# A change to a kernel

A Trainium2 kernel in Tile for eight cores. Each change is traced through the code before it is run; then its result is given, and at the end why.

## The reference

~~~python
import numpy as np
import jax
import jax.numpy as jnp
def _softmax(x, axis=-1):
    return jax.nn.softmax(x, axis=axis)
def _gelu(x):
    return jax.nn.gelu(x, approximate=True)
def _silu(x):
    return jax.nn.silu(x)
def _sigmoid(x):
    return jax.nn.sigmoid(x)
def _layernorm(x, axis=-1, eps=1e-05):
    m = jnp.mean(x, axis=axis, keepdims=True)
    v = jnp.var(x, axis=axis, keepdims=True)
    return (x - m) / jnp.sqrt(v + eps)
def _scatter_add(tgt, idx, src, axis=0):
    return tgt.at[idx].add(src)
def _segment_sum(src, seg, n):
    return jax.ops.segment_sum(src, seg, n)
kernel_name = 'mk_seq_postln_d1_jaxref_r4_426656'
def setup_float32(seed: int=0):
    np.random.seed(seed)
    _w = jnp.asarray
    def _L0_attn_setup():
        import jax, jax.numpy as jnp
        import numpy as np
        from jax import lax
        H = 16
        MB = 16
        LR = 1.0
        ROPE_BASE = 10000.0
        LN_EPS = 1e-05
        def _rotate_half(u):
            u1, u2 = jnp.split(u, 2, axis=-1)
            return jnp.concatenate([-u2, u1], axis=-1)
        key = jax.random.key(0)
        ks = jax.random.split(key, 4)
        B, S, D = (4, 1024, 512)
        x = jax.random.normal(ks[0], (B, S, D), dtype=jnp.float32)
        scale = 1.0 / np.sqrt(D)
        Wk = jax.random.normal(ks[1], (D, D), dtype=jnp.float32) * scale
        Wv = jax.random.normal(ks[2], (D, D), dtype=jnp.float32) * scale
        Wo = jax.random.normal(ks[3], (D, D), dtype=jnp.float32) * scale
        ln_gamma = jnp.ones((D,), dtype=jnp.float32)
        ln_beta = jnp.zeros((D,), dtype=jnp.float32)
        return {'x': x, 'Wk': Wk, 'Wv': Wv, 'Wo': Wo, 'ln_gamma': ln_gamma, 'ln_beta': ln_beta}
    _L0_attn_in = _L0_attn_setup()
    def _L0_ffn_setup():
        import jax, jax.numpy as jnp
        import numpy as np
        H = 512
        E = 8
        TOPK = 2
        I_MOE = 256
        I_SH = 1024
        def _silu_and_mul(gu):
            g, u = jnp.split(gu, 2, axis=-1)
            return jax.nn.silu(g) * u
        key = jax.random.key(0)
        ks = jax.random.split(key, 6)
        s = lambda *sh: 1.0 / np.sqrt(sh[-2])
        hidden_states = jax.random.normal(ks[0], (2, 256, H), dtype=jnp.float32)
        w_gate = jax.random.normal(ks[1], (H, E), dtype=jnp.float32) * (1.0 / np.sqrt(H))
        w_gate_up = jax.random.normal(ks[2], (E, H, 2 * I_MOE), dtype=jnp.float32) * (1.0 / np.sqrt(H))
        w_down = jax.random.normal(ks[3], (E, I_MOE, H), dtype=jnp.float32) * (1.0 / np.sqrt(I_MOE))
        w_sh_gate_up = jax.random.normal(ks[4], (H, 2 * I_SH), dtype=jnp.float32) * (1.0 / np.sqrt(H))
        w_sh_down = jax.random.normal(ks[5], (I_SH, H), dtype=jnp.float32) * (1.0 / np.sqrt(I_SH))
        return {'hidden_states': hidden_states, 'w_gate': w_gate, 'w_gate_up': w_gate_up, 'w_down': w_down, 'w_sh_gate_up': w_sh_gate_up, 'w_sh_down': w_sh_down}
    _L0_ffn_in = _L0_ffn_setup()
    _d = {'L0_attn_x': _L0_attn_in['x'], 'L0_attn_Wk': _L0_attn_in['Wk'], 'L0_attn_Wv': _L0_attn_in['Wv'], 'L0_attn_Wo': _L0_attn_in['Wo'], 'L0_attn_ln_gamma': _L0_attn_in['ln_gamma'], 'L0_attn_ln_beta': _L0_attn_in['ln_beta'], 'L0_ffn_w_gate': _L0_ffn_in['w_gate'], 'L0_ffn_w_gate_up': _L0_ffn_in['w_gate_up'], 'L0_ffn_w_down': _L0_ffn_in['w_down'], 'L0_ffn_w_sh_gate_up': _L0_ffn_in['w_sh_gate_up'], 'L0_ffn_w_sh_down': _L0_ffn_in['w_sh_down']}
    _x0 = _d['L0_attn_x']
    _d['L0_attn_x'] = jax.random.normal(jax.random.fold_in(jax.random.key(0), 1), (4, 512, 512), dtype=_x0.dtype)
    del _x0
    return _d
def reference_float32(L0_attn_x, L0_attn_Wk, L0_attn_Wv, L0_attn_Wo, L0_attn_ln_gamma, L0_attn_ln_beta, L0_ffn_w_gate, L0_ffn_w_gate_up, L0_ffn_w_down, L0_ffn_w_sh_gate_up, L0_ffn_w_sh_down):
    def _L0_attn_ref(x, Wk, Wv, Wo, ln_gamma, ln_beta):
        import jax, jax.numpy as jnp
        import numpy as np
        from jax import lax
        H = 16
        MB = 16
        LR = 1.0
        ROPE_BASE = 10000.0
        LN_EPS = 1e-05
        def _rotate_half(u):
            u1, u2 = jnp.split(u, 2, axis=-1)
            return jnp.concatenate([-u2, u1], axis=-1)
        B, S, Dm = x.shape
        Dh = Dm // H
        k = (x @ Wk.T).reshape(B, S, H, Dh).transpose(0, 2, 1, 3)
        v = (x @ Wv.T).reshape(B, S, H, Dh).transpose(0, 2, 1, 3)
        inv_freq = 1.0 / ROPE_BASE ** (jnp.arange(0, Dh, 2, dtype=jnp.float32) / Dh)
        t = jnp.arange(S, dtype=jnp.float32)
        freqs = t[:, None] * inv_freq[None, :]
        emb = jnp.concatenate([freqs, freqs], axis=-1)
        cos, sin = (jnp.cos(emb), jnp.sin(emb))
        k = k * cos + _rotate_half(k) * sin
        nmb = S // MB
        k_c = k.reshape(B, H, nmb, MB, Dh).transpose(2, 0, 1, 3, 4)
        v_c = v.reshape(B, H, nmb, MB, Dh).transpose(2, 0, 1, 3, 4)
        W0 = jnp.broadcast_to(jnp.eye(Dh, dtype=x.dtype), (B, H, Dh, Dh))
        inv_n = 2.0 / (MB * Dh)
        def step(W, kv):
            kc, vc = kv
            z = jnp.einsum('bhsd,bhde->bhse', kc, W)
            grad = jnp.einsum('bhsd,bhse->bhde', kc, (z - vc) * inv_n)
            return (W - LR * grad, z)
        _, zs = lax.scan(step, W0, (k_c, v_c))
        out = zs.transpose(1, 2, 0, 3, 4).reshape(B, H, S, Dh)
        out = out.transpose(0, 2, 1, 3).reshape(B, S, Dm)
        mu = jnp.mean(out, axis=-1, keepdims=True)
        var = jnp.var(out, axis=-1, keepdims=True)
        out = (out - mu) * lax.rsqrt(var + LN_EPS) * ln_gamma + ln_beta
        return out @ Wo.T
    def _L0_ffn_ref(hidden_states, w_gate, w_gate_up, w_down, w_sh_gate_up, w_sh_down):
        import jax, jax.numpy as jnp
        import numpy as np
        H = 512
        E = 8
        TOPK = 2
        I_MOE = 256
        I_SH = 1024
        def _silu_and_mul(gu):
            g, u = jnp.split(gu, 2, axis=-1)
            return jax.nn.silu(g) * u
        orig_shape = hidden_states.shape
        x = hidden_states.reshape(-1, orig_shape[-1])
        router_logits = x @ w_gate
        probs = jax.nn.softmax(router_logits, axis=-1)
        topk_w, topk_ids = jax.lax.top_k(probs, TOPK)
        topk_w = topk_w / jnp.sum(topk_w, axis=-1, keepdims=True)
        combine = jnp.sum(topk_w[..., None] * jax.nn.one_hot(topk_ids, E, dtype=x.dtype), axis=1)
        gu = jnp.einsum('th,ehf->etf', x, w_gate_up)
        act = _silu_and_mul(gu)
        eo = jnp.einsum('eti,eih->eth', act, w_down)
        routed = jnp.einsum('te,eth->th', combine, eo)
        shared = _silu_and_mul(x @ w_sh_gate_up) @ w_sh_down
        return (routed + shared).reshape(orig_shape)
    x = L0_attn_x
    x = _layernorm(x + _L0_attn_ref(x, L0_attn_Wk, L0_attn_Wv, L0_attn_Wo, L0_attn_ln_gamma, L0_attn_ln_beta), axis=-1)
    x = _layernorm(x + _L0_ffn_ref(x, L0_ffn_w_gate, L0_ffn_w_gate_up, L0_ffn_w_down, L0_ffn_w_sh_gate_up, L0_ffn_w_sh_down), axis=-1)
    return x
_drawn_inputs = setup_float32
def setup_float32(seed=0):
    import zlib
    import numpy as np
    out = dict(_drawn_inputs(seed))
    spreads = {'L0_attn_ln_gamma': (1.0, 0.2), 'L0_attn_ln_beta': (0.0, 0.1)}
    factors = {}
    for name, (base, spread) in spreads.items():
        noise = np.random.default_rng([zlib.crc32(name.encode()), seed]).standard_normal(out[name].shape)
        drawn = base * np.exp(spread * noise) if base else spread * noise
        out[name] = jnp.asarray(drawn.astype(out[name].dtype))
    for name, factor in factors.items():
        out[name] = (out[name] * factor).astype(out[name].dtype)
    return out
def setup_inputs():
    return {k: jnp.asarray(v).astype(jnp.bfloat16) for k, v in setup_float32(0).items()}
def reference(**inputs):
    out = reference_float32(**{k: v.astype(jnp.float32) for k, v in inputs.items()})
    return jax.tree.map(lambda v: v.astype(jnp.bfloat16), out)
~~~

## The kernel

This version passes the check below.

~~~python
import numpy as np
import ml_dtypes
from concourse import mybir, bass
from concourse.libnrt import PhysicalAddress, get_dma_mask_from_physical, logical_to_physical_core_id
BF = mybir.dt.bfloat16
HF = mybir.dt.float16
F32 = mybir.dt.float32
U32 = mybir.dt.uint32
ALU = mybir.AluOpType
ACTF = mybir.ActivationFunctionType
E = mybir.EngineType
ETA = 2.0 / (16 * 32)
EPS = 1e-5
NPRE = 4
WARM = 11
FILL = 10
GRP = [list(range(8))]
def input_shard_spec():
    return {"L0_attn_x": (("core_a", "core_b"), "hbm", None)}
def _tables():
    inv = 1.0 / 10000.0 ** (np.arange(0, 32, 2, dtype=np.float32) / 32)
    t = np.arange(512, dtype=np.float32)
    fr = t[:, None] * inv[None, :]
    emb = np.concatenate([fr, fr], -1)
    cos, sin = np.cos(emb), np.sin(emb)
    sin = np.concatenate([-sin[:, :16], sin[:, 16:]], -1)
    cs = np.stack([cos, sin], 1)
    tab = np.zeros((2, 128, 132), np.float16)
    for half in range(2):
        blk = cs[half * 256:(half + 1) * 256].reshape(2, 128, 2, 32).transpose(1, 0, 2, 3)
        tab[half, :, :128] = blk.reshape(128, 128)
        tab[half, :, 128] = half
    return tab
def kernel(tc, ins, outs):
    nc = tc.nc
    x_d = ins["L0_attn_x"][0]
    tab_d = nc.inline_tensor(_tables(), name="ropetab")
    SP, ACT, DVE, PE, POOL = nc.sync, nc.scalar, nc.vector, nc.tensor, nc.gpsimd
    with tc.tile_pool(name="drm", bufs=1, space=bass.MemoryType.DRAM) as drm, tc.sbuf_pool(name="cst", bufs=1) as cst, tc.sbuf_pool(name="att", bufs=1) as att, \
            tc.sbuf_pool(name="wrk", bufs=2) as wrk, tc.sbuf_pool(name="wts", bufs=1) as wts, \
            tc.psum_pool(name="psA", bufs=1) as psA, \
            tc.manual_schedule(engines={E.PE, E.DVE, E.Activation, E.Pool, E.SP}):
        x_sb = att.tile([128, 2, 512], BF, name="x_sb")
        w_in = {nm: att.tile([128, 4, 512], BF, name=nm) for nm in ("Wk",)}
        ident = cst.tile([128, 128], BF, name="ident_sb")
        ident_h = cst.tile([128, 128], HF, name="ident_h")
        tab = cst.tile([128, 132], HF, name="tab")
        flag = cst.tile([128, 1], F32, name="flag")
        gam = cst.tile([128, 4], BF, name="gam")
        bet = cst.tile([128, 4], BF, name="bet")
        wgate = cst.tile([128, 4, 8], BF, name="wgate")
        for t in range(2):
            SP.dma_start(out=x_sb[:, t], in_=x_d[t * 128:(t + 1) * 128, :])
        def load_w(nm):
            src = ins["L0_attn_" + nm].rearrange("(o p) d -> p o d", p=128)
            SP.dma_start(out=w_in[nm][:, 0:2], in_=src[:, 0:2])
            SP.dma_start(out=w_in[nm][:, 2:4], in_=src[:, 2:4])
        load_w("Wk")
        half = ACT.partition_id() % 2
        ACT.dma_start(out=tab[:], in_=tab_d[bass.ds(half, 1), :, :].rearrange("o p f -> (o p) f"))
        wT = {nm: att.tile([128, 4, 512], BF, name=nm + "T") for nm in ("Wk", "Wv", "Wo")}
        for k in range(4):
            SP.dma_start(out=wT["Wv"][:, k], in_=ins["L0_attn_Wv"][:, k * 128:(k + 1) * 128], transpose=True)
        with nc.allow_non_contiguous_dma(reason="tiny"):
            SP.dma_start(out=gam[:], in_=ins["L0_attn_ln_gamma"].rearrange("(k p) -> p k", p=128))
            SP.dma_start(out=bet[:], in_=ins["L0_attn_ln_beta"].rearrange("(k p) -> p k", p=128))
        SP.dma_start(out=wgate[:], in_=ins["L0_ffn_w_gate"].rearrange("(k p) e -> p k e", p=128))
        for k in range(4):
            SP.dma_start(out=wT["Wo"][:, k], in_=ins["L0_attn_Wo"][:, k * 128:(k + 1) * 128], transpose=True)
        m1 = flag[:]
        gus, dns, wdma = [], [], []
        sgu_d = ins["L0_ffn_w_sh_gate_up"].rearrange("(k p) (u n f) -> p n k u f", p=128, u=2, n=4)
        sdn_d = ins["L0_ffn_w_sh_down"].rearrange("(n k p) h -> p n k h", p=128, k=2)
        gu_d = ins["L0_ffn_w_gate_up"].rearrange("e (k p) (u f) -> p e k u f", p=128, u=2)
        dn_d = ins["L0_ffn_w_down"].rearrange("e (k p) h -> p e k h", p=128)
        for n in range(12):
            gus.append(wts.tile([128, 4, 2, 256], BF, name=f"gu{n}"))
            dns.append(wts.tile([128, 2, 512], BF, name=f"dn{n}"))
        def load_ffn(n):
            g, d = gus[n], dns[n]
            if n < 4:
                for k in range(4):
                    wdma.append(SP.dma_start(out=g[:, k], in_=sgu_d[:, n, k]))
                wdma.append(SP.dma_start(out=d[:], in_=sdn_d[:, n]))
            else:
                wdma.append(SP.dma_start(out=g[:].rearrange("p k u f -> p k (u f)"), in_=gu_d[:, n - 4].rearrange("p k u f -> p k (u f)")))
                wdma.append(SP.dma_start(out=d[:], in_=dn_d[:, n - 4]))
        for n in range(NPRE):
            load_ffn(n)
        ngx = [att.tile([128, 4, 4, 128], HF, name=f"ngx{t}") for t in range(2)]
        qx = [att.tile([128, 16, 4, 32], HF, name=f"qx{t}") for t in range(2)]
        edx = [att.tile([128, 3, 4, 128], HF, name=f"edx{t}") for t in range(2)]
        e6x = att.tile([128, 4, 128], HF, name="e6x")
        fx = att.tile([128, 4, 128], HF, name="fx")
        ux = att.tile([128, 4, 128], HF, name="ux")
        abx = att.tile([128, 4, 8, 128], HF, name="abx")
        winx = att.tile([128, 4, 128], HF, name="winx")
        n256 = cst.tile([128, 4, 128], HF, name="n256")
        mones = cst.tile([128, 128], HF, name="mones")
        idm = cst.tile([128, 128], HF, name="idm")
        pm = cst.tile([128, 2], HF, name="pm")
        pmb = cst.tile([128, 1], BF, name="pmb")
        epsc = cst.tile([128, 1], HF, name="epsc")
        cbd = drm.tile([2, 1024], BF, name="cbd")
        cbT = att.tile([8, 2, 128], BF, name="cbT")
        bg = cst.tile([128, 4, 128], BF, name="bg")
        mhalf = cst.tile([128, 1], F32, name="mhalf")
        gam32 = cst.tile([128, 4], F32, name="gam32")
        dum = cst.tile([128, 1], F32, name="dum")
        warm = att.tile([128, 512], BF, name="warm")
        DVE.memset(warm[:], 0.0)
        ioti = cst.tile([128, 128], F32, name="ioti")
        POOL.iota(ioti[:], pattern=[[1, 128]], base=0, channel_multiplier=-1, allow_small_or_imprecise_dtypes=True)
        DVE.memset(dum[:], 0.0)
        ACT.activation(dum[:], dum[:], ACTF.Silu)
        DVE.memset(mhalf[:], -0.5)
        DVE.tensor_scalar(ident[:], ioti[:], 0.0, None, op0=ALU.is_equal)
        DVE.tensor_copy(ident_h[:], ident[:])
        DVE.memset(ngx[0][:], 0.0)
        DVE.memset(ngx[1][:], 0.0)
        DVE.memset(abx[:, 2], 0.0)
        POOL.memset(edx[0][:], 0.0)
        POOL.memset(edx[1][:], 0.0)
        POOL.memset(qx[0][:], 0.0)
        POOL.tensor_scalar(n256[:], ident_h[:].unsqueeze(1).to_broadcast([128, 4, 128]), -256.0, None, op0=ALU.mult)
        POOL.memset(qx[1][:], 0.0)
        POOL.memset(abx[:, 0:2], 0.0)
        POOL.memset(mones[:], -1.0)
        POOL.memset(pm[:, 0:1], 1.0 / 512)
        POOL.memset(pm[:, 1:2], -1.0 / 512)
        POOL.memset(pmb[:], 1.0 / 512)
        POOL.memset(epsc[:], -EPS / 128)
        POOL.tensor_copy(flag[:], tab[:, 128:129])
        iot = cst.tile([128, 8], F32, name="iot")
        POOL.iota(iot[:], pattern=[[1, 8]], base=0, channel_multiplier=0, allow_small_or_imprecise_dtypes=True)
        om = cst.tile([128, 1], F32, name="om")
        POOL.tensor_scalar(om[:], m1, -1.0, 1.0, op0=ALU.mult, op1=ALU.add)
        POOL.tensor_scalar(idm[:], ident_h[:], om[:], None, op0=ALU.mult)
        rc = att.tile([128, 4, 32], F32, name="rc")
        wo_sb = att.tile([128, 4, 32], F32, name="wo_sb")
        got0 = wts.tile([128, 8, 512], BF, name="got0")
        got1 = wts.tile([128, 2, 8, 256], BF, name="got1")
        yo = att.tile([128, 2, 2, 256], BF, name="yo")
        pools = {"s": psA}
        def bank(nm, dt=F32, tag="s"):
            return pools[tag].tile([128, 512], dt, name=nm, tag=tag, bufs=4)
        def copy(eng, out, in_):
            if eng is ACT:
                return ACT.copy(out, in_)
            return eng.tensor_copy(out, in_)
        def g4(ap, k=4):
            return ap.rearrange("p (k i) -> p k i", k=k)
        def apart(insts):
            for n1, i1 in enumerate(insts):
                for i0 in insts[:n1]:
                    if i0.ins.engine != i1.ins.engine:
                        tc.declare_no_dep(i1.ins, i0.ins, reason="different quadrants")
        p = bank("warmp")
        for i in range(WARM):
            PE.matmul(p[:, 0:256], lhsT=warm[:, 0:128], rhs=warm[:, 0:256], start=True, stop=True)
        xT = att.tile([128, 4, 256], BF, name="xT")
        for t in range(2):
            p = bank(f"xTp{t}", BF)
            for k in range(4):
                PE.transpose(p[:, k * 128:(k + 1) * 128], x_sb[:, t, k * 128:(k + 1) * 128], ident[:])
            copy(DVE if t == 0 else ACT, xT[:, :, t * 128:(t + 1) * 128], g4(p[:]))
        def w_transpose(nm, o, eng):
            p = bank(f"{nm}p{o}", BF, "s")
            for k in range(4):
                PE.transpose(p[:, k * 128:(k + 1) * 128], w_in[nm][:, o, k * 128:(k + 1) * 128], ident[:])
            copy(eng, wT[nm][:, :, o * 128:(o + 1) * 128], g4(p[:]))
        def proj_part(p, nm, t, o):
            for k in range(4):
                PE.matmul(p[:, o * 128:(o + 1) * 128], lhsT=xT[:, k, t * 128:(t + 1) * 128], rhs=wT[nm][:, k, o * 128:(o + 1) * 128], start=(k == 0), stop=(k == 3))
        def proj(nm, t):
            p = bank(f"{nm}ps{t}")
            for k in range(4):
                PE.matmul(p[:], lhsT=xT[:, k, t * 128:(t + 1) * 128], rhs=wT[nm][:, k, :], start=(k == 0), stop=(k == 3))
            return p
        kv = [att.tile([128, 2, 512], HF, name=f"kv{t}") for t in range(2)]
        kT = [att.tile([128, 4, 128], HF, name=f"kT{t}") for t in range(2)]
        def rope(t, src, h0=0, nh=16):
            t1 = wrk.tile([128, 16, 32], HF, name="t1")
            t2 = wrk.tile([128, 16, 2, 16], HF, name="t2")
            cosb = tab[:, t * 64:t * 64 + 32].unsqueeze(1).to_broadcast([128, nh, 32])
            s1 = tab[:, t * 64 + 32:t * 64 + 48].unsqueeze(1).to_broadcast([128, nh, 16])
            s2 = tab[:, t * 64 + 48:t * 64 + 64].unsqueeze(1).to_broadcast([128, nh, 16])
            pv = src.rearrange("p (h a i) -> p h a i", h=nh, a=2)
            DVE.tensor_mul(t2[:, 0:nh, 0], pv[:, :, 1], s1)
            DVE.tensor_mul(t2[:, 0:nh, 1], pv[:, :, 0], s2)
            DVE.tensor_mul(t1[:, 0:nh], src.rearrange("p (h d) -> p h d", h=nh), cosb)
            DVE.tensor_add(kv[t][:, 0, h0 * 32:(h0 + nh) * 32], t1[:, 0:nh].rearrange("p h d -> p (h d)"), t2[:, 0:nh].rearrange("p h a i -> p (h a i)"))
        def kT_tr(t, eng):
            p = bank(f"kTp{t}", HF)
            for g in range(4):
                PE.transpose(p[:, g * 128:(g + 1) * 128], kv[t][:, 0, g * 128:(g + 1) * 128], ident_h[:])
            copy(eng, kT[t][:], g4(p[:]))
        def gram(t):
            gq = gpool.tile([128, 4, 4, 128], F32, name=f"gq{t}", tag="q")
            for g in range(4):
                for j in range(4):
                    kh = kT[t][32 * j:32 * j + 32, g, :]
                    PE.matmul(gq[:, j, g], lhsT=kh, rhs=kh, start=True, stop=True)
            return gq
        def gram_evac(t, gq, engs):
            ii = []
            for a in range(4):
                blk = (slice(32 * a, 32 * a + 16), slice(None), slice(None), slice(32 * a + 16, 32 * a + 32))
                if engs[a] is DVE:
                    ii.append(DVE.tensor_scalar(ngx[t][blk], gq[blk], ETA, None, op0=ALU.mult))
                else:
                    ii.append(ACT.mul(ngx[t][blk], gq[blk], ETA))
            apart(ii)
        gctx = tc.psum_pool(name="psG", bufs=1)
        gpool = gctx.__enter__()
        w_transpose("Wk", 0, DVE)
        w_transpose("Wk", 1, ACT)
        w_transpose("Wk", 2, DVE)
        kraw = wrk.tile([128, 2, 512], HF, name="kraw", bufs=1)
        kp0 = [bank(f"kp0{i}") for i in range(2)]
        def k0_part(o):
            for k in range(4):
                PE.matmul(kp0[o // 2][:, (o % 2) * 128:(o % 2) * 128 + 128], lhsT=xT[:, k, 0:128], rhs=wT["Wk"][:, k, o * 128:(o + 1) * 128], start=(k == 0), stop=(k == 3))
        w_transpose("Wk", 3, DVE)
        k0_part(0)
        k0_part(1)
        ACT.copy(kraw[:, 0, 0:256], kp0[0][:, 0:256])
        rope(0, kraw[:, 0, 0:256], 0, 8)
        k0_part(2)
        k0_part(3)
        ACT.copy(kraw[:, 0, 256:512], kp0[1][:, 0:256])
        rope(0, kraw[:, 0, 256:512], 8, 8)
        kp1 = proj("Wk", 1)
        ACT.copy(kraw[:, 1], kp1[:])
        rope(1, kraw[:, 1])
        bbx = [att.tile([128, 2, 8, 128], HF, name=f"bbx{i}", tag=("Wk", "WkT")[i]) for i in range(2)]
        POOL.memset(bbx[0][:], 0.0)
        POOL.tensor_copy(gam32[:], gam[:])
        vp0 = bank("vp0")
        def v0_part(k):
            PE.matmul(vp0[:], lhsT=xT[:, k, 0:128], rhs=wT["Wv"][:, k, :], start=(k == 0), stop=(k == 3))
        for k in range(3):
            v0_part(k)
        kT_tr(0, ACT)
        v0_part(3)
        gq0 = gram(0)
        ACT.copy(kv[0][:, 1], vp0[:])
        gram_evac(0, gq0, (DVE, DVE, ACT, ACT))
        kT_tr(1, DVE)
        vp1 = bank("vp1")
        def v1_part(k):
            PE.matmul(vp1[:], lhsT=xT[:, k, 128:256], rhs=wT["Wv"][:, k, :], start=(k == 0), stop=(k == 3))
        v1_part(0)
        v1_part(1)
        p_sb = [att.tile([128, 512], HF, name=f"p_sb{t}") for t in range(2)]
        r_sb = [att.tile([128, 512], HF, name=f"r_sb{t}") for t in range(2)]
        def pq(t, evac=True):
            ps = []
            for hh in range(2):
                p = bank(f"pq{t}{hh}")
                for h8 in range(8):
                    h = hh * 8 + h8
                    g, j = divmod(h, 4)
                    PE.matmul(p[:, h8 * 64:(h8 + 1) * 64].rearrange("p (u d) -> p u d", u=2), lhsT=ngx[t][:, j, g, :],
                              rhs=kv[t][:, :, h * 32:(h + 1) * 32], start=True, stop=True)
                ps.append(p)
            if evac:
                pq_out(t, ps)
            return ps
        def pq_out(t, ps, engs=(DVE, ACT)):
            for hh, p in enumerate(ps):
                pv = p[:].rearrange("p (h u d) -> p h u d", u=2, d=32)
                sl = slice(hh * 256, hh * 256 + 256)
                def hd(ap):
                    return ap[:, sl].rearrange("p (h d) -> p h d", d=32)
                if engs[0]:
                    DVE.tensor_sub(hd(p_sb[t]), hd(kv[t][:, 0]), pv[:, :, 0])
                if engs[1]:
                    ACT.copy(hd(r_sb[t]), pv[:, :, 1])
        pq_mm = pq(0, False)
        pq_out(0, pq_mm, (DVE, None))
        gq1 = gram(1)
        v1_part(2)
        v1_part(3)
        gram_evac(1, gq1, (ACT, DVE, DVE, ACT))
        DVE.tensor_copy(bg[:, :, 0:64], bet[:].unsqueeze(2).to_broadcast([128, 4, 64]))
        DVE.tensor_scalar(bg[:, :, 64:128], gam[:].unsqueeze(2).to_broadcast([128, 4, 64]), 1.0 / 512, None, op0=ALU.mult)
        ACT.copy(kv[1][:, 1], vp1[:])
        pq_out(0, pq_mm, (None, ACT))
        gctx.__exit__(None, None, None)
        bctx = tc.psum_pool(name="psB", bufs=1)
        pools["b"] = bctx.__enter__()
        def q_out(t, engs):
            for a in range(4):
                rows = slice(32 * a, 32 * a + 32)
                if engs[a] is None:
                    continue
                engs[a].tensor_sub(qx[t][rows, :, a, :], kv[t][rows, 1, :].rearrange("p (h d) -> p h d", d=32), r_sb[t][rows, :].rearrange("p (h d) -> p h d", d=32))
        def a_mats(t):
            aq = pools["b"].tile([128, 4, 4, 128], F32, name=f"aq{t}", tag="q", bufs=1)
            PE.matmul(aq[:, 0].rearrange("p g i -> p (g i)"), lhsT=ident_h[:], rhs=n256[:].rearrange("p g i -> p (g i)"), start=True, stop=False)
            for a in (1, 2, 3, 0):
                rows = slice(32 * a, 32 * a + 32)
                for g in range(4):
                    gs = slice(g * 128, g * 128 + 128)
                    kk, pp = kv[t][rows, 0, gs], p_sb[t][rows, gs]
                    if a == 0:
                        PE.matmul(aq[:, 0, g], lhsT=kk, rhs=pp, start=False, stop=(g == 3))
                    else:
                        PE.matmul(aq[:, a, g], lhsT=pp, rhs=kk, start=True, stop=True)
            return aq
        def scaled(eng, dst, src, c):
            if eng is ACT:
                return ACT.mul(dst, src, c)
            return eng.tensor_scalar(dst, src, c, None, op0=ALU.mult)
        def quads(dst, src, c, engs):
            ii = []
            for j in range(4):
                q = slice(32 * j, 32 * j + 32)
                ii.append(scaled(engs[j], dst[q, ..., q], src[q, ..., q], c))
            apart(ii)
            return ii
        sa = att.tile([128, 3, 8, 32], HF, name="sa")
        sb = att.tile([128, 4, 8, 32], HF, name="sb")
        bb = att.tile([128, 4, 8, 32], HF, name="bb")
        def a_evac(t, aq, engs, engs0):
            i3 = quads(edx[t][:], aq[:, 1:4], -ETA, engs)
            ii = []
            for j in range(4):
                q = slice(32 * j, 32 * j + 32)
                ii.append(scaled(engs0[j], sa[q, 0, t * 4:t * 4 + 4], aq[q, 0, :, q], -ETA))
            apart(ii)
            for i0 in ii:
                for i1 in i3:
                    if i0.ins.engine != i1.ins.engine:
                        tc.declare_no_dep(i0.ins, i1.ins, reason="different banks")
        bqs = {}
        def b_mats(t):
            p = bank(f"bq{t}", F32, "z" if t else "s")
            for g in range(4):
                for j in range(4):
                    h = g * 4 + j
                    PE.matmul(p[32 * j:32 * j + 32, g * 128:(g + 1) * 128], lhsT=kv[t][:, 0, h * 32:(h + 1) * 32],
                              rhs=qx[t][:, h].rearrange("p a d -> p (a d)"), start=True, stop=True)
            bqs[t] = p
        def b_evac(t):
            v = bqs[t][:].rearrange("p (g a d) -> p a g d", g=4, a=4)
            ACT.mul(sb[:, 0, t * 4:t * 4 + 4], v[:, 0], ETA)
            ACT.mul(bb[:, 1:4, t * 4:t * 4 + 4], v[:, 1:4], ETA)
        def expand(dst, src, engs):
            for j in range(4):
                if engs[j] is None:
                    continue
                copy(engs[j], dst[32 * j:32 * j + 32, ..., 32 * j:32 * j + 32], src[32 * j:32 * j + 32])
        pT = att.tile([128, 4, 256], HF, name="pT")
        def pT_out(t):
            ACT.copy(pT[:, :, t * 128:(t + 1) * 128], g4(pTp[:, t]))
        V4 = (DVE, DVE, DVE, DVE)
        flat = "p g i -> p (g i)"
        def fill(n):
            p = bank("fill")
            for _ in range(n):
                PE.matmul(p[:, 0:256], lhsT=warm[:, 0:128], rhs=warm[:, 0:256], start=True, stop=True)
        aq0 = a_mats(0)
        q_out(0, (POOL, POOL, None, None))
        pq_mm = pq(1, False)
        a_evac(0, aq0, (DVE, ACT, ACT, ACT), (DVE, DVE, ACT, ACT))
        pq_out(1, pq_mm)
        bwp = bank("bw")
        for k in range(4):
            PE.matmul(bwp[:], lhsT=bg[:, k], rhs=wT["Wo"][:, k, :], start=(k == 0), stop=(k == 3))
        q_out(0, (None, None, DVE, DVE))
        q_out(1, (POOL, None, None, None))
        POOL.memset(bbx[1][:], 0.0)
        POOL.memset(abx[:, 3, 0:4], 0.0)
        POOL.memset(winx[:], 0.0)
        aq1 = a_mats(1)
        q_out(1, (None, DVE, None, None))
        b_mats(0)
        a_evac(1, aq1, (DVE, DVE, ACT, ACT), (DVE, ACT, ACT, ACT))
        pTp = pools["s"].tile([128, 2, 512], HF, name="pTp", tag="s", bufs=4)
        for t in range(2):
            for g in range(4):
                PE.transpose(pTp[:, t, g * 128:(g + 1) * 128], p_sb[t][:, g * 128:(g + 1) * 128], ident_h[:])
        fill(3)
        q_out(1, (None, None, DVE, DVE))
        b_evac(0)
        bctx.__exit__(None, None, None)
        bctx = tc.psum_pool(name="psZ", bufs=1)
        pools["z"] = bctx.__enter__()
        woG = att.tile([128, 4, 512], HF, name="woG", tag="Wv")
        xb = att.tile([128, 2, 512], F32, name="xb", tag="Wo")
        bw = wrk.tile([128, 512], HF, name="bw", bufs=1)
        wom = wrk.tile([128, 512], HF, name="wom", bufs=1)
        def scale(k, eng=DVE):
            if eng is ACT:
                ACT.mul(woG[:, k], wT["Wo"][:, k], gam32[:, k:k + 1])
            else:
                eng.tensor_scalar(woG[:, k], wT["Wo"][:, k], gam32[:, k:k + 1], None, op0=ALU.mult)
        def center(k, eng=DVE):
            eng.tensor_sub(woG[:, k], woG[:, k], wom[:])
        xsT = att.tile([128, 4, 256], HF, name="xsT")
        xpT = att.tile([128, 4, 128], HF, name="xpT")
        def xT_mm(t):
            p = bank(f"xsp{t}")
            for g in range(4):
                for a in range(4):
                    c0 = t * 128 + a * 32
                    PE.matmul(p[:, g * 128 + a * 32:g * 128 + a * 32 + 32], lhsT=(ident_h[:] if a == 0 else abx[:, a - 1, t * 4 + g, :]),
                              rhs=pT[:, g, c0:c0 + 32], start=True, stop=True)
            return p
        s4a = att.tile([128, 4, 32], HF, name="s4a")
        a_ps, b_ps = {}, {}
        def cha(s):
            pa = a_ps[s] = bank(f"cha{s}")
            na = 8 if s < 3 else 4
            PE.matmul(pa[:, 0:na * 32], lhsT=ident_h[:], rhs=sa[:, s - 1, 0:na].rearrange(flat), start=True, stop=False)
            for i in range(na):
                PE.matmul(pa[:, i * 32:i * 32 + 32], lhsT=edx[i // 4][:, s - 1, i % 4, :], rhs=sa[:, s - 1, i], start=False, stop=(i == na - 1))
        def a_out(s):
            ACT.copy(sa[:, s], g4(a_ps[s][:, 0:256], 8)) if s < 3 else ACT.copy(s4a[:], g4(a_ps[s][:, 0:128]))
        def chb(s):
            pb = b_ps[s] = bank(f"chb{s}")
            if s > 1:
                PE.matmul(pb[:, 0:256], lhsT=ident_h[:], rhs=bb[:, s].rearrange(flat), start=True, stop=False)
            PE.matmul(pb[:, 0:256], lhsT=ident_h[:], rhs=sb[:, s - 1].rearrange(flat), start=(s == 1), stop=False)
            for i in range(8):
                PE.matmul(pb[:, i * 32:i * 32 + 32], lhsT=edx[i // 4][:, s - 1, i % 4, :], rhs=sb[:, s - 1, i], start=False, stop=(i == 7 and s > 1))
            if s == 1:
                PE.matmul(pb[:, 0:256], lhsT=ident_h[:], rhs=bb[:, s].rearrange(flat), start=False, stop=True)
        def b_out(s):
            ACT.copy(sb[:, s], g4(b_ps[s][:, 0:256], 8))
        p6 = bank("e6t", HF, "z")
        for g in range(4):
            PE.transpose(p6[:, g * 128:(g + 1) * 128], edx[1][:, 1, g], ident_h[:])
        copy(DVE, e6x[:], g4(p6[:]))
        cha(1)
        a_out(1)
        b_mats(1)
        b_evac(1)
        DVE.tensor_copy(wom[:], bwp[:])
        pf = bank("fp", F32, "z")
        PE.matmul(pf[:], lhsT=ident_h[:], rhs=edx[1][:, 2].rearrange(flat), start=True, stop=False)
        PE.matmul(pf[:], lhsT=ident_h[:], rhs=edx[1][:, 1].rearrange(flat), start=False, stop=False)
        for g in range(4):
            PE.matmul(pf[:, g * 128:(g + 1) * 128], lhsT=e6x[:, g, :], rhs=edx[1][:, 2, g, :], start=False, stop=(g == 3))
        expand(abx[:, 1], sa[:, 1], V4)
        expand(abx[:, 0], sa[:, 0], (POOL,) * 4)
        expand(bbx[0][:, 0], sb[:, 0], (POOL,) * 4)
        chb(1)
        pT_out(0)
        copy(DVE, fx[:], g4(pf[:]))
        scale(0)
        b_out(1)
        pT_out(1)
        pu = bank("uup", F32, "z")
        for g in range(4):
            gs = slice(g * 128, g * 128 + 128)
            PE.matmul(pu[:, gs], lhsT=abx[:, 1, 4 + g, :], rhs=ident_h[:], start=(g == 0), stop=False)
        chb(2)
        cha(2)
        for g in range(4):
            gs = slice(g * 128, g * 128 + 128)
            PE.matmul(pu[:, gs], lhsT=abx[:, 1, 4 + g, :], rhs=fx[:, g, :], start=False, stop=(g == 3))
        expand(bbx[0][:, 1], sb[:, 1], V4)
        scale(1)
        b_out(2)
        a_out(2)
        copy(ACT, ux[:], g4(pu[:]))
        chb(3)
        cha(3)
        b_out(3)
        a_out(3)
        expand(abx[:, 2], sa[:, 2], V4)
        px1 = xT_mm(1)
        copy(ACT, xpT[:], g4(px1[:]))
        scale(3, ACT)
        DVE.tensor_copy(bw[0:64], wom[0:64])
        DVE.tensor_copy(bw[64:128], wom[0:64])
        expand(bbx[1][:, 0], sb[:, 2], (POOL, POOL, POOL, None))
        p = bank("wout")
        pv = g4(p[:, 0:128])
        for g in range(4):
            PE.matmul(pv[:, g], lhsT=ux[:, g, :], rhs=s4a[:, g], start=(g == 0), stop=False)
        for g in range(4):
            PE.matmul(pv[:, g], lhsT=ux[:, g, :], rhs=sb[:, 3, g], start=False, stop=(g == 3))
        wout_i = DVE.tensor_add(wo_sb[:], pv, sb[:, 3, 4:8])
        npre = len(wdma)
        for n in range(NPRE, 8):
            load_ffn(n)
        for w in wdma[npre:]:
            tc.add_manual_dep(w.ins, wout_i.ins.name, mybir.DependencyInfo(mybir.DependencyClass.Sync, mybir.DependencyReason.DATA), reason="throttle")
        with tc.collective(replica_groups=GRP, shared_outs=[rc[:], got0[:], got1[:]], sems=4) as cc:
            for arm in tc.SwitchCoreId([E.Pool], n=128):
                base = arm.logical - arm.logical % 8
                peer = PhysicalAddress.from_phys(logical_to_physical_core_id(base + (arm.logical % 8 ^ 1)))
                cc.remote_dma(rc[:], wo_sb[:], remote_sem=cc.sems[0], pid=peer.pnc, routing_id=peer.rid,
                              dma_engine_mask=get_dma_mask_from_physical(arm.pa.phys, peer.phys))
            POOL.tensor_add(xb[:, 0], x_sb[:, 0], bw[:])
            expand(abx[:, 3, 0:4], s4a[:], V4)
            expand(bbx[1][:, 1, 0:4], sb[:, 3, 0:4], V4)
            expand(bbx[1][:, 0], sb[:, 2], (None, None, None, DVE))
            DVE.tensor_copy(wom[0:64], wom[64:128])
            scale(2)
            zb = [[bank(f"zb{t}{hf}", F32, "z") for hf in range(2)] for t in range(2)]
            def zcol(t, g):
                return zb[t][g // 2][:, (g % 2) * 128:(g % 2) * 128 + 128]
            for t in range(2):
                for g in range(4):
                    PE.matmul(zcol(t, g), lhsT=r_sb[t][:, g * 128:(g + 1) * 128], rhs=ident_h[:], start=(g % 2 == 0), stop=False)
            px0 = xT_mm(0)
            copy(ACT, xsT[:, :, 0:128], g4(px0[:]))
            pxs = bank("xsp")
            for g in range(4):
                PE.matmul(pxs[:, g * 128:(g + 1) * 128], lhsT=abx[:, 3, g, :], rhs=xpT[:, g, :], start=True, stop=True)
            copy(ACT, xsT[:, :, 128:256], g4(pxs[:]))
            for t in range(2):
                for g in range(4):
                    for a in range(1, 4):
                        PE.matmul(zcol(t, g)[:, 32 * a:32 * a + 32], lhsT=bbx[(a - 1) // 2][:, (a - 1) % 2, t * 4 + g, :],
                                  rhs=pT[:, g, t * 128 + a * 32:t * 128 + a * 32 + 32], start=False, stop=False)
            for hf in range(2):
                PE.matmul(g4(zb[0][hf][:, 0:256], 2), lhsT=idm[:], rhs=xsT[:, 2 * hf:2 * hf + 2, 0:128], start=False, stop=False)
            for g in range(4):
                PE.matmul(zcol(1, g), lhsT=bbx[1][:, 1, g, :], rhs=xpT[:, g, :], start=False, stop=False)
            for hf in range(2):
                PE.matmul(g4(zb[1][hf][:, 0:256], 2), lhsT=idm[:], rhs=xsT[:, 2 * hf:2 * hf + 2, 128:256], start=False, stop=False)
            center(3, POOL)
            center(2, POOL)
            cc.wait_inc(cc.sems[0], 16, acquire=[rc[:]])
            for q_, eng in enumerate((DVE, DVE, ACT, ACT)):
                q = slice(32 * q_, 32 * q_ + 32)
                if eng is ACT:
                    ACT.mul(winx[q, :, q], rc[q], m1[q])
                else:
                    DVE.tensor_scalar(winx[q, :, q], rc[q], m1[q], None, op0=ALU.mult)
            center(0)
            zT = att.tile([128, 4, 256], HF, name="zT")
            hs16 = att.tile([128, 2, 512], HF, name="hs16")
            x2T = att.tile([128, 4, 256], HF, name="x2T")
            cbx = att.tile([128, 2, 8, 128], BF, name="cbx", tag="WvT")
            res = [{}, {}]
            def z_mm(t):
                for g in range(4):
                    PE.matmul(zcol(t, g), lhsT=winx[:, g, :], rhs=xsT[:, g, t * 128:(t + 1) * 128], start=False, stop=(g % 2 == 1))
            def rstd(v, nm):
                rs = wrk.tile([128, 1], F32, name=nm)
                DVE.tensor_scalar(rs[:], v, EPS, None, op0=ALU.add)
                POOL.tensor_tensor(rs[:], rs[:], mhalf[:], op=ALU.pow)
                return rs
            def z_out(t):
                zsq = wrk.tile([128, 4, 128], BF, name="zsq")
                for hf in range(2):
                    eng = DVE if t == 0 and hf == 0 else ACT
                    copy(eng, zT[:, 2 * hf:2 * hf + 2, t * 128:(t + 1) * 128], g4(zb[t][hf][:, 0:256], 2))
                    if t == 0:
                        zh = zT[:, 2 * hf:2 * hf + 2, 0:128]
                        if eng is ACT:
                            ACT.activation(zsq[:, 2:4], zh, ACTF.Square)
                        else:
                            DVE.tensor_mul(zsq[:, 0:2], zh, zh)
                res[t]["zsq"] = zsq
            def z_stat(t):
                p = bank(f"zst{t}")
                for k in range(4):
                    PE.matmul(p[:, 0:2], lhsT=zT[:, k, t * 128:(t + 1) * 128], rhs=pm[:], start=(k == 0), stop=False)
                PE.matmul(p[:, 2:3], lhsT=mones[:], rhs=epsc[:], start=False, stop=False)
                for k in range(4):
                    PE.matmul(p[:, 2:3], lhsT=res[t]["zsq"][:, k, :], rhs=pmb[:], start=False, stop=(k == 3))
                res[t]["zst"] = p
            def z_rs(t):
                p = res[t]["zst"]
                rs = wrk.tile([128, 1], F32, name="zrs")
                DVE.tensor_scalar(rs[:], p[:, 0:1], p[:, 1:2], p[:, 2:3], op0=ALU.mult, op1=ALU.add)
                POOL.tensor_tensor(rs[:], rs[:], mhalf[:], op=ALU.pow)
                res[t]["zrs"] = rs
            def wo_mm(t):
                p = bank(f"wops{t}")
                for k in range(4):
                    if k == 1:
                        z_stat(t)
                    PE.matmul(p[:], lhsT=zT[:, k, t * 128:(t + 1) * 128], rhs=woG[:, k, :], start=(k == 0), stop=(k == 3))
                res[t]["wops"] = p
            def hs_out(t, h):
                if h == 0:
                    res[t]["sq"] = wrk.tile([128, 2, 256], BF, name="sq")
                    res[t]["ss"] = wrk.tile([128, 4], F32, name="ss")
                sq, ss = res[t]["sq"], res[t]["ss"]
                sl = slice(h * 256, h * 256 + 256)
                DVE.scalar_tensor_tensor(hs16[:, t, sl], res[t]["wops"][:, sl], res[t]["zrs"][:], xb[:, t, sl], op0=ALU.mult, op1=ALU.add, accum_out=ss[:, 2 + h:3 + h])
                ACT.activation(sq[:, h], hs16[:, t, sl], ACTF.Square, scale=512 ** -0.5, accum_out=ss[:, h:h + 1])
            def hs_stats(t):
                ss = res[t]["ss"]
                mm = wrk.tile([128, 2], F32, name="mm")
                DVE.tensor_scalar(mm[:, 0:1], ss[:, 2:3], ss[:, 3:4], -1.0 / 512, op0=ALU.add, op1=ALU.mult)
                DVE.scalar_tensor_tensor(mm[:, 1:2], mm[:, 0:1], mm[:, 0:1], ss[:, 0:1], op0=ALU.mult, op1=ALU.subtract)
                rs = wrk.tile([128, 1], F32, name="hrs")
                DVE.tensor_scalar(rs[:], ss[:, 1:2], mm[:, 1:2], EPS, op0=ALU.subtract, op1=ALU.add)
                POOL.tensor_tensor(rs[:], rs[:], mhalf[:], op=ALU.pow)
                res[t]["mm"], res[t]["h"] = mm, rs
            def x2_diag(t):
                DVE.tensor_scalar(hs16[:, t], hs16[:, t], res[t]["mm"][:, 0:1], None, op0=ALU.add)
                dd = wrk.tile([128, 128], HF, name="dd")
                DVE.tensor_scalar(dd[:], ident_h[:], res[t]["h"][:], None, op0=ALU.mult)
                res[t]["dd"] = dd
            def x2_tr(t):
                ps = [bank(f"x2Tp{t}{hf}") for hf in range(2)]
                dd = res[t]["dd"]
                for hf in range(2):
                    for k in range(2):
                        PE.matmul(ps[hf][:, k * 128:k * 128 + 128], lhsT=hs16[:, t, (hf * 2 + k) * 128:(hf * 2 + k) * 128 + 128], rhs=dd[:], start=True, stop=True)
                for hf in range(2):
                    copy((DVE, ACT)[hf], x2T[:, hf * 2:hf * 2 + 2, t * 128:(t + 1) * 128], g4(ps[hf][:, 0:256], 2))
            def router_a(t):
                p = bank(f"lg{t}")
                for k in range(4):
                    PE.matmul(p[:, 0:8], lhsT=x2T[:, k, t * 128:(t + 1) * 128], rhs=wgate[:, k, :], start=(k == 0), stop=(k == 3))
                lg = wrk.tile([128, 8], F32, name="lg")
                DVE.tensor_copy(lg[:], p[:, 0:8])
                m8 = wrk.tile([128, 8], F32, name="m8")
                i8 = wrk.tile([128, 8], U32, name="i8")
                DVE.max(m8[:], lg[:])
                DVE.max_index(i8[:], m8[:], lg[:])
                if8 = wrk.tile([128, 2], F32, name="if8")
                dl = wrk.tile([128, 1], F32, name="dl")
                DVE.tensor_sub(dl[:], m8[:, 1:2], m8[:, 0:1])
                th = wrk.tile([128, 1], F32, name="th")
                ACT.activation(th[:], dl[:], ACTF.Tanh, scale=0.5)
                DVE.tensor_copy(if8[:], i8[:, 0:2])
                res[t]["r"] = (th, if8)
            def router_b(t):
                th, if8 = res[t]["r"]
                w12 = wrk.tile([128, 2], F32, name="w12")
                DVE.tensor_scalar(w12[:, 0:1], th[:], -0.5, 0.5, op0=ALU.mult, op1=ALU.add)
                DVE.tensor_scalar(w12[:, 1:2], th[:], 0.5, 0.5, op0=ALU.mult, op1=ALU.add)
                c1 = wrk.tile([128, 8], F32, name="c1")
                c2 = wrk.tile([128, 8], F32, name="c2")
                cb = wrk.tile([128, 8], BF, name="cb")
                DVE.tensor_scalar(c1[:], iot[:], if8[:, 0:1], w12[:, 0:1], op0=ALU.is_equal, op1=ALU.mult)
                DVE.tensor_scalar(c2[:], iot[:], if8[:, 1:2], w12[:, 1:2], op0=ALU.is_equal, op1=ALU.mult)
                DVE.tensor_add(cb[:], c1[:], c2[:])
                res[t]["cb"] = cb
            def router_c(t):
                p = bank(f"cbp{t}")
                PE.matmul(p[0:8, 0:128], lhsT=res[t]["cb"][:], rhs=ident[:], start=True, stop=True)
                ACT.copy(cbT[:, t], p[0:8, 0:128])
                SP.dma_start(out=cbd[t].rearrange("(e i) -> e i", e=8), in_=cbT[:, t])
                SP.dma_start(out=cbx[:, t].rearrange("p e i -> p (e i)"), in_=cbd[t:t + 1, :].to_broadcast([128, 1024]))
            z_mm(0)
            z_mm(1)
            z_out(0)
            z_out(1)
            center(1)
            wo_mm(0)
            z_rs(0)
            POOL.tensor_add(xb[:, 1], x_sb[:, 1], bw[:])
            z1 = zT[:, :, 128:256]
            DVE.tensor_mul(res[1]["zsq"][:], z1, z1)
            hs_out(0, 0)
            hs_out(0, 1)
            wo_mm(1)
            z_rs(1)
            hs_stats(0)
            fill(FILL)
            x2_diag(0)
            hs_out(1, 0)
            x2_tr(0)
            hs_out(1, 1)
            hs_stats(1)
            acc = [[bank(f"acc{i}", F32, "z") for i in range(3)]]
            acc = [[(acc[0][0][:], slice(0, 512))], [(acc[0][1][:, 0:256], slice(0, 256)), (acc[0][2][:, 0:256], slice(256, 512))]]
            def gate_up(t, n):
                pv = bank("gup")[:].rearrange("p (u f i) -> p u f i", u=2, f=2)
                for u in range(2):
                    for f in range(2):
                        for k in range(4):
                            PE.matmul(pv[:, u, f], lhsT=gus[n][:, k, u, f * 128:(f + 1) * 128], rhs=x2T[:, k, t * 128:(t + 1) * 128], start=(k == 0), stop=(k == 3))
                sl = wrk.tile([128, 2, 128], BF, name="sl")
                a = wrk.tile([128, 2, 128], BF, name="ac", bufs=5)
                ACT.activation(sl[:], pv[:, 0], ACTF.Silu)
                DVE.tensor_mul(a[:], pv[:, 1], sl[:])
                if n >= 4:
                    a2 = wrk.tile([128, 2, 128], BF, name="ac2", bufs=5)
                    DVE.tensor_mul(a2[:], a[:], cbx[:, t, n - 4, :].unsqueeze(1).to_broadcast([128, 2, 128]))
                    a = a2
                return a
            def resid(t):
                for ap, sl in acc[t]:
                    PE.matmul(ap, lhsT=res[t]["dd"][:], rhs=hs16[:, t, sl], start=True, stop=False)
            def down(t, n, a):
                for ap, sl in acc[t]:
                    for k in range(2):
                        PE.matmul(ap, lhsT=a[:, k, :], rhs=dns[n][:, k, sl], start=False, stop=(n == 11 and k == 1))
            def finish_a(t):
                stt = wrk.tile([128, 2, 6], F32, name="yst")
                mv = wrk.tile([128, 2], F32, name="ymv")
                m = len(acc[t])
                for i, (ap, sl) in enumerate(acc[t]):
                    DVE.bn_stats(stt[:, i], ap)
                DVE.bn_aggr(mv[:], stt[:, 0:m].rearrange("p m s -> p (m s)"))
                res[t]["ymv"] = mv
                res[t]["yrs"] = rstd(mv[:, 1:2], "yrs")
            def finish_b(t):
                mv, rs = res[t]["ymv"], res[t]["yrs"]
                outp = [yo[:, t, 0], yo[:, t, 1]] if t else [yo[:, t].rearrange("p h i -> p (h i)")]
                if t == 0:
                    DVE.tensor_scalar(outp[0], acc[0][0][0], mv[:, 0:1], rs[:], op0=ALU.subtract, op1=ALU.mult)
                else:
                    for (ap, sl), dst in zip(acc[1], outp):
                        DVE.tensor_scalar(dst, ap, mv[:, 0:1], rs[:], op0=ALU.subtract, op1=ALU.mult)
                for arm in tc.SwitchCoreId([E.Pool], n=128):
                    base = arm.logical - arm.logical % 8
                    r = arm.logical % 8
                    r0 = PhysicalAddress.from_phys(logical_to_physical_core_id(base))
                    for h, src in enumerate(outp):
                        cc.remote_dma(got1[:, h, r] if t else got0[:, r], src, remote_sem=cc.sems[1 + t + h], pid=r0.pnc, routing_id=r0.rid,
                                      dma_engine_mask=get_dma_mask_from_physical(arm.pa.phys, r0.phys))
                    if r == 0:
                        for h in range(len(outp)):
                            cc.wait_inc(cc.sems[1 + t + h], 4 * 16 + 4 * 8, acquire=[got1[:, h] if t else got0[:]])
            steps = [(0, n) for n in range(4)] + [(1, n) for n in range(4)] + [(0, n) for n in range(4, 12)] + [(1, n) for n in range(4, 12)]
            acts = {}
            for i, (t, n) in enumerate(steps):
                acts[t, n] = gate_up(t, n)
                if i == 0:
                    x2_diag(1)
                    router_a(0)
                elif i == 1:
                    x2_tr(1)
                    router_b(0)
                elif i == 2:
                    router_a(1)
                elif i == 3:
                    router_c(0)
                    load_ffn(8)
                    load_ffn(9)
                elif i == 4:
                    router_b(1)
                elif i == 5:
                    router_c(1)
                    load_ffn(10)
                    load_ffn(11)
                if n == 0:
                    resid(t)
                if i > 2:
                    down(*steps[i - 3], acts.pop(steps[i - 3]))
                if (t, n) == (1, 6):
                    finish_a(0)
                if (t, n) == (1, 7):
                    finish_b(0)
            down(1, 9, acts[1, 9])
            down(1, 10, acts[1, 10])
            down(1, 11, acts[1, 11])
            finish_a(1)
            finish_b(1)
        bctx.__exit__(None, None, None)
        of = outs[0].rearrange("b s d -> (b s) d").rearrange("(r t p) d -> p t r d", r=8, t=2)
        pieces = [(of[:, 0], got0[:])] + [(of[:, 1, :, h * 256:(h + 1) * 256], got1[:, h]) for h in range(2)]
        for o_ap, g_ap in pieces:
            for arm in tc.SwitchCoreId([E.SP], n=128):
                if arm.logical % 8 == 0:
                    SP.dma_start(out=o_ap, in_=g_ap)
~~~

## The check

Each version is built for the chip and then run in the instruction-level simulator with its race detector on. The run must end, and the outputs must be finite and agree with the reference within bounds. A version can fail by a data race, a semaphore race, a deadlock, NaN or inf, wrong values, a read of memory that it has not written, or a refusal by the build. The simulator fills memory that was never written with NaN and refuses most reads of bytes that still belong to an earlier tile. Tile gives a tile its slot at its first write; tiles of one tag take their slots in the order in which the code first writes them, while other ready work may be reordered; a deadlock over slots is found when the kernel is built.

## Change 1, to the kernel above

~~~diff
--- before.py
+++ after.py
@@ -521,14 +521,10 @@
                                   rhs=pT[:, g, t * 128 + a * 32:t * 128 + a * 32 + 32], start=False, stop=False)
             for hf in range(2):
                 PE.matmul(g4(zb[0][hf][:, 0:256], 2), lhsT=idm[:], rhs=xsT[:, 2 * hf:2 * hf + 2, 0:128], start=False, stop=False)
-            for g in range(4):
-                PE.matmul(zcol(1, g), lhsT=bbx[1][:, 1, g, :], rhs=xpT[:, g, :], start=False, stop=False)
-            for hf in range(2):
-                PE.matmul(g4(zb[1][hf][:, 0:256], 2), lhsT=idm[:], rhs=xsT[:, 2 * hf:2 * hf + 2, 128:256], start=False, stop=False)
-            center(3, POOL)
+            center(1, POOL)
             center(2, POOL)
             cc.wait_inc(cc.sems[0], 16, acquire=[rc[:]])
-            for q_, eng in enumerate((DVE, DVE, ACT, ACT)):
+            for q_, eng in enumerate((DVE, DVE, DVE, ACT)):
                 q = slice(32 * q_, 32 * q_ + 32)
                 if eng is ACT:
                     ACT.mul(winx[q, :, q], rc[q], m1[q])
@@ -585,10 +581,11 @@
                 if h == 0:
                     res[t]["sq"] = wrk.tile([128, 2, 256], BF, name="sq")
                     res[t]["ss"] = wrk.tile([128, 4], F32, name="ss")
-                sq, ss = res[t]["sq"], res[t]["ss"]
+                ss = res[t]["ss"]
                 sl = slice(h * 256, h * 256 + 256)
                 DVE.scalar_tensor_tensor(hs16[:, t, sl], res[t]["wops"][:, sl], res[t]["zrs"][:], xb[:, t, sl], op0=ALU.mult, op1=ALU.add, accum_out=ss[:, 2 + h:3 + h])
-                ACT.activation(sq[:, h], hs16[:, t, sl], ACTF.Square, scale=512 ** -0.5, accum_out=ss[:, h:h + 1])
+            def hs_sq(t, h):
+                ACT.activation(res[t]["sq"][:, h], hs16[:, t, h * 256:h * 256 + 256], ACTF.Square, scale=512 ** -0.5, accum_out=res[t]["ss"][:, h:h + 1])
             def hs_stats(t):
                 ss = res[t]["ss"]
                 mm = wrk.tile([128, 2], F32, name="mm")
@@ -647,17 +644,23 @@
                 SP.dma_start(out=cbd[t].rearrange("(e i) -> e i", e=8), in_=cbT[:, t])
                 SP.dma_start(out=cbx[:, t].rearrange("p e i -> p (e i)"), in_=cbd[t:t + 1, :].to_broadcast([128, 1024]))
             z_mm(0)
+            for g in range(4):
+                PE.matmul(zcol(1, g), lhsT=bbx[1][:, 1, g, :], rhs=xpT[:, g, :], start=False, stop=False)
+            for hf in range(2):
+                PE.matmul(g4(zb[1][hf][:, 0:256], 2), lhsT=idm[:], rhs=xsT[:, 2 * hf:2 * hf + 2, 128:256], start=False, stop=False)
             z_mm(1)
             z_out(0)
             z_out(1)
-            center(1)
+            center(3)
             wo_mm(0)
             z_rs(0)
             POOL.tensor_add(xb[:, 1], x_sb[:, 1], bw[:])
             z1 = zT[:, :, 128:256]
             DVE.tensor_mul(res[1]["zsq"][:], z1, z1)
             hs_out(0, 0)
+            hs_sq(0, 0)
             hs_out(0, 1)
+            hs_sq(0, 1)
             wo_mm(1)
             z_rs(1)
             hs_stats(0)
@@ -665,7 +668,9 @@
             x2_diag(0)
             hs_out(1, 0)
             x2_tr(0)
+            hs_sq(1, 0)
             hs_out(1, 1)
+            hs_sq(1, 1)
             hs_stats(1)
             acc = [[bank(f"acc{i}", F32, "z") for i in range(3)]]
             acc = [[(acc[0][0][:], slice(0, 512))], [(acc[0][1][:, 0:256], slice(0, 256)), (acc[0][2][:, 0:256], slice(256, 512))]]
@@ -728,10 +733,9 @@
                 elif i == 1:
                     x2_tr(1)
                     router_b(0)
-                elif i == 2:
-                    router_a(1)
                 elif i == 3:
                     router_c(0)
+                    router_a(1)
                     load_ffn(8)
                     load_ffn(9)
                 elif i == 4:
~~~

### Trace

1. The hunks, in order.
   - Hunk 1a moves two matmul loops out of the pre-wait region. They add `bbx[1][:, 1, g, :]` × `xpT` and `idm` × `xsT[..., 128:256]` into `zb[1]` (two banks of tag "z").
   - Hunk 1b turns `center(3, POOL)` into `center(1, POOL)`, touching `woG[:, 1]` and `wom`.
   - Hunk 1c moves quadrant 2 (partitions 64–95) of `winx` from ACT to DVE.
   - Hunk 2 splits the ACT Square out of `hs_out` into `hs_sq`, touching `sq`, `hs16` and `ss` columns 0 and 1.
   - Hunk 3 puts the moved matmuls between `z_mm(0)` and `z_mm(1)`, turns `center(1)` into `center(3)` on DVE, and adds `hs_sq(0, 0)` and `hs_sq(0, 1)`.
   - Hunk 4 places `hs_sq(1, 0)` after `x2_tr(0)`, and `hs_sq(1, 1)` after `hs_out(1, 1)`.
   - Hunk 5 moves `router_a(1)` from i == 2 to i == 3, after `router_c(0)`. It touches tag "s" of PSUM and the router tiles in `wrk`.

2. Does the accumulation in `zb[1]` keep all its terms?
   - The first writes are the `r_sb` matmuls with `start=(g % 2 == 0)`: g=0 and g=2 start banks `zb10` and `zb11`, while g=1 and g=3 add with the flag clear and find their columns' bits clear. These stay where they were, as does the `bbx` loop over a=1..3.
   - Then come `z_mm(0)`, which writes only `zb[0]`, the moved loops with `start=False`, and `z_mm(1)` with `stop` at g=1 and g=3.
   - The Trainium skill's PSUM page says a first matmul clears bits in its own bank and the quadrants it writes. `zb` holds four separate 512-column F32 tiles of one bank each, with `bufs=4`, so no start in between touches `zb10` or `zb11`.
   - No start falls between the moved adds and the old ones there. The sum has the same terms, in the same order.

3. Are the moved operands still intact at the later place?
   - `xpT` is written once by ACT from `px1`. `xsT[:, :, 128:256]` is written by ACT from `pxs`, before the collective wait.
   - `bbx[1]` has tag "WkT", and no later tile takes that tag. `cbx` takes "WvT", whose `wT["Wv"]` was last read by `v1_part(3)`.
   - `idm` is a constant. Nothing overwrites a moved operand.

4. Can the new PE order stall? `z_mm(0)` waits on `winx`, which waits on `rc`. The peer's `rc` comes from `wo_sb`, sent before this region, and `wo_sb` depends on the "wout" matmuls, which are earlier still. The moved loops now sit behind that wait, but neither the remote send nor any writer of `winx` reads `zb[1]`. No cycle arises.

5. Is each `woG` block centered exactly once, after its scale and before `wo_mm(0)`?
   - The calls are now `center(1, POOL)`, `center(2, POOL)`, `center(0)` and `center(3)`: four distinct values of k.
   - The scales come earlier: `scale(0)` and `scale(1)` on DVE in the chain, `scale(3, ACT)` after `px1`, and `scale(2)` inside the collective before the centers.
   - `wom` becomes complete with `DVE.tensor_copy(wom[0:64], wom[64:128])`, also before them. `bw` was copied from `wom[0:64]` before that overwrite.
   - `center(1, POOL)` is an SBUF-only HF subtraction in the same shape as `center(2, POOL)`, so GpSimd meets no PSUM operand. `wo_mm(0)` at k=1 and k=3 follows both centers in the code, and Tile orders the read after the write. Closed.

6. The third `winx` quadrant on DVE is `DVE.tensor_scalar(winx[q, :, q], rc[q], m1[q], ...)` with q = 64..95. The input, the F32 pointer scalar and the output all start at partition 64. `cc.wait_inc(..., acquire=[rc[:]])` precedes it, and both DVE and ACT already consumed `rc` after that acquire. Off-diagonal blocks keep the zeros from `POOL.memset(winx[:], 0.0)`. All four quadrants are written, so `z_mm` reads no unwritten byte.

7. Who writes what `hs_sq` uses?
   - `hs_out(t, 0)` sets `res[t]["sq"]` and `res[t]["ss"]` before any `hs_sq(t, ·)`. `hs_sq(t, h)` reads the half that `hs_out(t, h)` wrote. Columns: DVE fills 2 and 3, ACT fills 0 and 1.
   - `hs_stats(0)` follows both `hs_sq(0, ·)`, and `hs_stats(1)` follows both `hs_sq(1, ·)`.
   - `x2_diag(t)` rewrites `hs16` in place. `x2_diag(0)` comes after `hs_stats(0)`; `x2_diag(1)` comes at i == 0, after `hs_sq(1, 1)`. The squares therefore see the unshifted values, as the variance formula needs.
   - Two "sq" and two "ss" tiles fit in `bufs=2`.

8. Can delaying `hs_sq(1, 0)` behind the ACT copy of `x2_tr(0)` deadlock?
   - ACT now runs the `x2Tp01` copy, then `hs_sq(1, 0)`, then `hs_sq(1, 1)`. The copy needs the hf=1 matmuls, which need a slot of tag "s".
   - First-write order is wops0, zst0, wops1, zst1, fill, x2Tp00, x2Tp01, over four slots. `zst0`, `zst1` and `wops0` are finished by `z_rs(0)`, `z_rs(1)` and `hs_out(0, 1)`, all earlier, and `fill` has no reader. Slots come from a free pool, so x2Tp01 need not take `wops1`'s.
   - Suppose it does take wops1's slot. PE hf=1 then waits for DVE `hs_out(1, 1)`. DVE reaches that after the hf=0 copy, which needs only x2Tp00.
   - Would `hs_out(1, 1)` wait for `hs_sq(1, 0)`? It writes `hs16[:, 1, 256:512]` and `ss[:, 3:4]`. `hs_sq(1, 0)` reads `hs16[:, 1, 0:256]` and writes `ss[:, 0:1]`. The bytes are disjoint, so no edge follows and the cycle stays open even there.

9. The router move, by hand.
   - i=0 runs `router_a(0)`; i=1 runs `x2_tr(1)` and `router_b(0)`; i=2 runs no router part; i=3 runs `router_c(0)` then `router_a(1)`; i=4 runs `router_b(1)`; i=5 runs `router_c(1)`.
   - `router_a(1)` reads `x2T[:, :, 128:256]` from i=1, and `res[1]["r"]` is set before i=4.
   - Each router tag has two tiles in two slots.
   - At i=3 tag "s" goes gup, cbp0, lg1, then gup at i=4. Their readers are the ACT Silu and DVE multiply, the ACT copy, and the DVE copy, each in its queue ahead of the readers of the next gup.
   - ACT `Tanh` waits on DVE `dl`, which sits behind the multiply of step 3, whose Silu is earlier on ACT. No loop forms.
   - `cbx[:, 1]` is first read at step 16, for (1, 4), after `router_c(1)` at i=5.

10. Do later parts shift? `acc` takes three "z" slots from `zb`. The last `zb[1]` reads are in `z_out(1)`, which still follows `z_mm(1)`. `z_out(0)` reads `zb[0]` while PE writes `zb[1]`, in different banks, so they do not collide. Semaphore counts on `cc.sems` are untouched.

11. The changes only reorder work, with every term, column and block still produced once. The riskiest new access is `hs_sq(1, 0)` behind the `x2_tr(0)` copy. It is closed by `ss[:, 2 + h:3 + h]` against `ss[:, h:h + 1]`, together with the slots already free in tag "s". The forecast is a pass.

Verdict before the run: it passes the check (chance of passing: 92 in 100).

### Result

The version passed the check.

## Why change 1 passed

A near version gave wrong values:

~~~text
AssertionError: relative error 2.480474e-02 > 2e-2
assert 0.02480474199058956 < 0.02
~~~

From that version to this one:

~~~diff
--- before.py
+++ after.py
@@ -652,7 +652,7 @@
             z_out(0)
             z_out(1)
+            center(3)
             wo_mm(0)
             z_rs(0)
-            center(3)
             POOL.tensor_add(xb[:, 1], x_sb[:, 1], bw[:])
             z1 = zT[:, :, 128:256]
~~~

One place where the change can break is the swap of centers. `center(3, POOL)` leaves the early region, and k=3 is now centered only by the new `center(3)` on DVE, placed just before `wo_mm(0)`.

`scale(3, ACT)` leaves `woG[:, 3]` scaled by gamma but not yet reduced by `wom`. `wo_mm(0)` multiplies `zT` with all four blocks, so every block must have been centered before it in the code. Tile takes each dependency from that order: a read placed after the write waits for it, and a read placed before it legally takes the old bytes.

In the near version `center(3)` stands after `wo_mm(0)` and `z_rs(0)`. `wo_mm(0)` then uses three centered blocks and one uncentered, while `wo_mm(1)` gets all four. Without centering, that block's share of the mean of z is not removed, so the tokens of t=0 are off. The write waits for the read, so the order is clean and the only message is "relative error 2.480474e-02 > 2e-2". The differing line is the only cause available. That Tile follows code order comes from its dependency tracking; the need for centering comes from the code.

The other moves keep all terms: the `zb[1]` adds keep their order, and `hs_sq` precedes `hs_stats` and the in-place `x2_diag`.

The trace in hindsight. The forecast was right. Step 5 decided it: it lists the four center calls, checks the scales and `wom`, and puts the centers of k=1 and k=3 before `wo_mm(0)`. The near version breaks this for k=3.

Step 11 is false in "The changes only reorder work": quadrant 2 of `winx` moves from ACT to DVE, block 1's center from DVE to POOL, and block 3's from POOL to DVE. Steps 5 and 6 check those engine changes themselves. Step 11 also ranks `hs_sq(1, 0)` as the riskiest access, while the near run shows that the place of `center(3)` decides between right and wrong values.

The pass settles the slot question of step 8 and the router order of step 9 for the build and the simulator; the chip was not run.

To carry over. When a preparation done in place on one block of a matmul operand is moved to another point or engine, check for each block that it still stands in the code before the first matmul reading it; Tile keeps code order between conflicting accesses to a tile, so a late one gives finite wrong values with no race.
